# Ordering of the tensor engine's last window products against the vector engine's window adds, at the end of the edge loop of a GNN layer

A Trainium2 kernel in raw Bass, reviewed for correctness before it was run.

## The reference

~~~python
import numpy as np
import jax
import jax.numpy as jnp
def _softmax(x, axis=-1):
    return jax.nn.softmax(x, axis=axis)
def _gelu(x):
    return jax.nn.gelu(x, approximate=True)
def _silu(x):
    return jax.nn.silu(x)
def _sigmoid(x):
    return jax.nn.sigmoid(x)
def _layernorm(x, axis=-1, eps=1e-05):
    m = jnp.mean(x, axis=axis, keepdims=True)
    v = jnp.var(x, axis=axis, keepdims=True)
    return (x - m) / jnp.sqrt(v + eps)
def _scatter_add(tgt, idx, src, axis=0):
    return tgt.at[idx].add(src)
def _segment_sum(src, seg, n):
    return jax.ops.segment_sum(src, seg, n)
kernel_name = 'mk_gnn_preln_d1_gnn_r8_0c8c36'
def setup_inputs(seed: int=0):
    np.random.seed(seed)
    _w = jnp.asarray
    def _rec_inputs():
        import jax
        import jax.numpy as jnp
        _gk = jax.random.key(seed)
        x = -0.0005121 + 1.001 * jax.random.normal(jax.random.fold_in(_gk, 1), (12500, 64), jnp.float32)
        src = jax.random.randint(jax.random.fold_in(_gk, 2), (200000,), 0, 12500, jnp.int32)
        dst = jnp.minimum((12500 * jax.random.uniform(jax.random.fold_in(_gk, 3), (200000,)) ** 2.0).astype(jnp.int32), 99999)
        _o = jnp.argsort(dst, stable=True)
        src = src[_o]
        dst = dst[_o]
        edge_attr_64 = 0.000189758 + 1.00013 * jax.random.normal(jax.random.fold_in(_gk, 12), (200000, 64), jnp.float32)
        return (x, src, dst, edge_attr_64)
    x, src, dst, edge_attr_64 = _rec_inputs()
    def _L0_gnn_setup():
        import jax, jax.numpy as jnp
        import numpy as np
        N, E, H, G = (6250, 100000, 64, 256)
        HID = 64
        EPS = 1e-05
        def _mk_mlp(key, n_in, n_out, hid=HID):
            ks = jax.random.split(key, 8)
            def lin(k, i, o):
                s = 1.0 / np.sqrt(i)
                return (jax.random.uniform(k, (i, o), jnp.float32, -s, s), jnp.zeros((o,), jnp.float32))
            w0, b0 = lin(ks[0], n_in, hid)
            w1, b1 = lin(ks[1], hid, hid)
            w2, b2 = lin(ks[2], hid, hid)
            g = jnp.ones((hid,), jnp.float32)
            be = jnp.zeros((hid,), jnp.float32)
            wo, bo = lin(ks[3], hid, n_out)
            return (w0, b0, w1, b1, w2, b2, g, be, wo, bo)
        def _mlp(h, w0, b0, w1, b1, w2, b2, g, be, wo, bo):
            h = jax.nn.relu(h @ w0 + b0)
            h = jax.nn.relu(h @ w1 + b1)
            h = jax.nn.relu(h @ w2 + b2)
            mu = jnp.mean(h, axis=-1, keepdims=True)
            var = jnp.mean(jnp.square(h - mu), axis=-1, keepdims=True)
            h = (h - mu) / jnp.sqrt(var + EPS) * g + be
            return h @ wo + bo
        key = jax.random.key(seed)
        ks = jax.random.split(key, 8)
        d = {}
        d['x'] = jax.random.normal(ks[0], (N, H), jnp.float32)
        d['edge_index'] = jax.random.randint(ks[1], (2, E), 0, N, dtype=jnp.int32)
        d['edge_attr'] = jax.random.normal(ks[2], (E, H), jnp.float32)
        d['u'] = jax.random.normal(ks[3], (G, H), jnp.float32)
        d['batch'] = jnp.sort(jax.random.randint(ks[4], (N,), 0, G, dtype=jnp.int32))
        p1 = _mk_mlp(ks[5], 2 * H, H)
        p2 = _mk_mlp(ks[6], 3 * H, H)
        names1 = ['w1_0', 'b1_0', 'w1_1', 'b1_1', 'w1_2', 'b1_2', 'g1', 'be1', 'w1_o', 'b1_o']
        names2 = ['w2_0', 'b2_0', 'w2_1', 'b2_1', 'w2_2', 'b2_2', 'g2', 'be2', 'w2_o', 'b2_o']
        for n, v in zip(names1, p1):
            d[n] = v
        for n, v in zip(names2, p2):
            d[n] = v
        return d
    _L0_gnn_all = _L0_gnn_setup()
    _L0_gnn_in = {k: v for k, v in _L0_gnn_all.items() if k in ('u', 'w1_0', 'b1_0', 'w1_1', 'b1_1', 'w1_2', 'b1_2', 'g1', 'be1', 'w1_o', 'b1_o', 'w2_0', 'b2_0', 'w2_1', 'b2_1', 'w2_2', 'b2_2', 'g2', 'be2', 'w2_o', 'b2_o')}
    del _L0_gnn_all
    return {'x': x, 'src': src, 'dst': dst, 'edge_attr_64': edge_attr_64, 'L0_gnn_u': _L0_gnn_in['u'], 'L0_gnn_w1_0': _L0_gnn_in['w1_0'], 'L0_gnn_b1_0': _L0_gnn_in['b1_0'], 'L0_gnn_w1_1': _L0_gnn_in['w1_1'], 'L0_gnn_b1_1': _L0_gnn_in['b1_1'], 'L0_gnn_w1_2': _L0_gnn_in['w1_2'], 'L0_gnn_b1_2': _L0_gnn_in['b1_2'], 'L0_gnn_g1': _L0_gnn_in['g1'], 'L0_gnn_be1': _L0_gnn_in['be1'], 'L0_gnn_w1_o': _L0_gnn_in['w1_o'], 'L0_gnn_b1_o': _L0_gnn_in['b1_o'], 'L0_gnn_w2_0': _L0_gnn_in['w2_0'], 'L0_gnn_b2_0': _L0_gnn_in['b2_0'], 'L0_gnn_w2_1': _L0_gnn_in['w2_1'], 'L0_gnn_b2_1': _L0_gnn_in['b2_1'], 'L0_gnn_w2_2': _L0_gnn_in['w2_2'], 'L0_gnn_b2_2': _L0_gnn_in['b2_2'], 'L0_gnn_g2': _L0_gnn_in['g2'], 'L0_gnn_be2': _L0_gnn_in['be2'], 'L0_gnn_w2_o': _L0_gnn_in['w2_o'], 'L0_gnn_b2_o': _L0_gnn_in['b2_o']}
def reference(x, src, dst, edge_attr_64, L0_gnn_u, L0_gnn_w1_0, L0_gnn_b1_0, L0_gnn_w1_1, L0_gnn_b1_1, L0_gnn_w1_2, L0_gnn_b1_2, L0_gnn_g1, L0_gnn_be1, L0_gnn_w1_o, L0_gnn_b1_o, L0_gnn_w2_0, L0_gnn_b2_0, L0_gnn_w2_1, L0_gnn_b2_1, L0_gnn_w2_2, L0_gnn_b2_2, L0_gnn_g2, L0_gnn_be2, L0_gnn_w2_o, L0_gnn_b2_o):
    import jax
    import jax.numpy as jnp
    def _L0_gnn_ref(x, edge_index, edge_attr, u, batch, w1_0, b1_0, w1_1, b1_1, w1_2, b1_2, g1, be1, w1_o, b1_o, w2_0, b2_0, w2_1, b2_1, w2_2, b2_2, g2, be2, w2_o, b2_o):
        import jax, jax.numpy as jnp
        import numpy as np
        N, E, H, G = (6250, 100000, 64, 256)
        HID = 64
        EPS = 1e-05
        def _mk_mlp(key, n_in, n_out, hid=HID):
            ks = jax.random.split(key, 8)
            def lin(k, i, o):
                s = 1.0 / np.sqrt(i)
                return (jax.random.uniform(k, (i, o), jnp.float32, -s, s), jnp.zeros((o,), jnp.float32))
            w0, b0 = lin(ks[0], n_in, hid)
            w1, b1 = lin(ks[1], hid, hid)
            w2, b2 = lin(ks[2], hid, hid)
            g = jnp.ones((hid,), jnp.float32)
            be = jnp.zeros((hid,), jnp.float32)
            wo, bo = lin(ks[3], hid, n_out)
            return (w0, b0, w1, b1, w2, b2, g, be, wo, bo)
        def _mlp(h, w0, b0, w1, b1, w2, b2, g, be, wo, bo):
            h = jax.nn.relu(h @ w0 + b0)
            h = jax.nn.relu(h @ w1 + b1)
            h = jax.nn.relu(h @ w2 + b2)
            mu = jnp.mean(h, axis=-1, keepdims=True)
            var = jnp.mean(jnp.square(h - mu), axis=-1, keepdims=True)
            h = (h - mu) / jnp.sqrt(var + EPS) * g + be
            return h @ wo + bo
        row, col = (edge_index[0], edge_index[1])
        msg = jnp.concatenate([x[row], edge_attr], axis=1)
        msg = _mlp(msg, w1_0, b1_0, w1_1, b1_1, w1_2, b1_2, g1, be1, w1_o, b1_o)
        agg = jax.ops.segment_sum(msg, col, num_segments=x.shape[0])
        h = jnp.concatenate([x, agg, u[batch]], axis=1)
        return x + _mlp(h, w2_0, b2_0, w2_1, b2_1, w2_2, b2_2, g2, be2, w2_o, b2_o)
    edge_index = jnp.stack([src, dst])
    batch0 = jnp.zeros((12500,), jnp.int32)
    h = jnp.maximum(_layernorm(x, axis=-1), 0.0)
    x = x + _L0_gnn_ref(h, edge_index, edge_attr_64, L0_gnn_u, batch0, L0_gnn_w1_0, L0_gnn_b1_0, L0_gnn_w1_1, L0_gnn_b1_1, L0_gnn_w1_2, L0_gnn_b1_2, L0_gnn_g1, L0_gnn_be1, L0_gnn_w1_o, L0_gnn_b1_o, L0_gnn_w2_0, L0_gnn_b2_0, L0_gnn_w2_1, L0_gnn_b2_1, L0_gnn_w2_2, L0_gnn_b2_2, L0_gnn_g2, L0_gnn_be2, L0_gnn_w2_o, L0_gnn_b2_o)
    return x
_drawn_inputs = setup_inputs
def setup_inputs(seed=0):
    import zlib
    import numpy as np
    out = dict(_drawn_inputs(seed))
    spreads = {'L0_gnn_b1_0': (0.0, 0.1),
     'L0_gnn_b1_1': (0.0, 0.1),
     'L0_gnn_b1_2': (0.0, 0.1),
     'L0_gnn_g1': (1.0, 0.2),
     'L0_gnn_be1': (0.0, 0.1),
     'L0_gnn_b1_o': (0.0, 0.1),
     'L0_gnn_b2_0': (0.0, 0.367),
     'L0_gnn_b2_1': (0.0, 0.1),
     'L0_gnn_b2_2': (0.0, 0.1),
     'L0_gnn_g2': (1.0, 0.2),
     'L0_gnn_be2': (0.0, 0.1),
     'L0_gnn_b2_o': (0.0, 0.1)}
    factors = {}
    for name, (base, spread) in spreads.items():
        noise = np.random.default_rng([zlib.crc32(name.encode()), seed]).standard_normal(out[name].shape)
        drawn = base * np.exp(spread * noise) if base else spread * noise
        out[name] = jnp.asarray(drawn.astype(out[name].dtype))
    for name, factor in factors.items():
        out[name] = (out[name] * factor).astype(out[name].dtype)
    return out
~~~

## The kernel before

This version failed with a data race:

~~~text
PsumBankConflict: PSUM bank conflict (core 0): PE WRITE(agg) and the earlier DVE READ(agg) both use PSUM bank 5, partitions 0-31, and nothing orders them: the earlier instruction is DVE instruction #7151 and engine PE is only synchronized with DVE instructions through #7149. Two engines may not access one 2048-byte PSUM bank within the same 32-partition quadrant at the same time, reads included and whether or not their bytes overlap (here partitions 0-63 on DVE and 0-63 on PE): the bank is one single-ported RAM per partition and the hardware does not arbitrate. On trn2 the NEFF runs to completion and NRT reports TRAINIUM_NC_ERROR_TYPE_PSUM_COLLISION (NRT_EXEC_COMPLETED_WITH_ERR, code 1004), a colliding read can return corrupted data and a colliding Activation or DVE write is mostly dropped; measured for every pairing of a PE write, an Activation read or write and a DVE read or write in one block, clean across quadrants and across banks. Order the two with a semaphore wait, or put them on different banks. (neuron-cc's scheduler fences such pairs, in a pass concourse does not run; Tile serializes the accesses to each PSUM bank.)
Prior Instruction I-2188 : DVE TensorTensor out=[dt.float32@node_in_set:R[DVE_tmp_2191][[13376, 64], [1, 64]]] in=[dt.float32@node_in_set:R[DVE_tmp_2191][[13376, 64], [1, 64]], dt.float32@agg_set+64:[[512, 64], [1, 64]]] op=AluOpType.add  update:S[s_add]++1
[cut]
~~~

Parts that the change does not touch are left out, as marked.

~~~python
import concourse.bass as bass
from concourse import mybir
from contextlib import ExitStack
def weight_columns():
    at, c = {}, 0
    for name, n in (("l0h", 128), ("l0e", 128), ("l1", 128), ("l2", 128), ("bias1", 3), ("n1", 128), ("n2", 128),
                    ("l0", 64), ("n0", 64), ("w1o", 64), ("w2a", 64), ("w2u", 64), ("w2o", 64), ("bias2", 3),
                    ("col", 6), ("bo", 64)):
        at[name] = (c, n)
        c += n
    return at, c
def gnn_layer(nc, x, src, dst, edge_attr, packed, out):
    f32, i32 = mybir.dt.float32, mybir.dt.int32
    ALU, ACT, AX = mybir.AluOpType, mybir.ActivationFunctionType, mybir.AxisListType
    P = 128
    N, H = x.shape
    E = src.shape[0]
    EPS = 1e-5
    TILES = 8
    HALF = TILES // 2
    GROUP = TILES * P
    CHUNK = 2 * P
    CPG = GROUP // CHUNK
    WIN = 64
    GROUPS = 2 * -(-E // (2 * GROUP))
    FULL = E // GROUP
    assert FULL == GROUPS - 1 and E % 2 == 0 and GROUPS >= 6
    CHUNKS = GROUPS * CPG
    CBLK = -(-CHUNKS // P)
    NODES = HALF * P
    NBLK = -(-N // NODES)
    LASTP = (N - (NBLK - 1) * NODES) // HALF
    assert (N - (NBLK - 1) * NODES) % HALF == 0 and NBLK > 1
    PAIRS = -(-NBLK // 2)
    NBE = 2 * PAIRS
    AGGW = NBE * NODES + WIN
    NPT = HALF // 2
    PARTS = 2 * NBE
    T0 = 4
    assert GROUPS > PARTS + 9
    PAD = -float(1 << 22)
    SLOW = 64
    assert E % SLOW == 0
    REALC = -(-E // CHUNK)
    TAILC = REALC - FULL * CPG
    TABK = -(-CBLK // 2)
    TABS = 2 * TABK
    NATS = sum(1 for n in (E // (P * CHUNK), E % (P * CHUNK) // CHUNK, E % CHUNK) if n)
    WC = 4
    XSTEP = -(-(NBLK - 1) // 6)
    XPIECES = [(b, min(b + XSTEP, NBLK - 1)) for b in range(0, NBLK - 1, XSTEP)]
    AT, COLS = weight_columns()
    ALLT = NPT + 2 * TILES
    NODE_T, RAW_T, OUT_T = 0, NPT, NPT + TILES
    ZSPLIT = AGGW * 2 // 5 // 64 * 64
    OUTS = [sum(16 * ((min(2 * q + 2, NBLK) - 2 * q > (2 * q + 2 >= NBLK)) + (2 * q + 2 >= NBLK))
                for q in range(PAIRS) if q % 2 == k) for k in range(2)]
    ctx = ExitStack()
    with ctx:
        def sb(name, shape, dt=f32):
            return ctx.enter_context(nc.sbuf_tensor(name, shape, dt))
        def sem(name):
            return ctx.enter_context(nc.semaphore(name))
# ... lines 64 to 113 left out
        def bank(name):
            return ctx.enter_context(nc.psum_tensor(name, [P, 512], f32))
        ps_ta, ps_tb, ps_l0, ps_l1, ps_l2, ps_agg = (bank(n) for n in ("ta", "tb", "l0", "l1", "l2", "agg"))
        ps_t2 = [bank("t2a"), bank("t2b")]
        AW = CPG * WIN
# ... lines 119 to 152 left out
        s_agg = sem("s_agg")
        s_add = sem("s_add")
        s_dve = sem("s_dve")
        s_st = sem("s_st")
# ... lines 157 to 177 left out
        def chunks_in(g):
            return TAILC if isinstance(g, int) and g == GROUPS - 1 else CPG
        def span(i):
            if not isinstance(i, int) or i >= T0:
                return NODE_T, ALLT
            return RAW_T, ALLT if i > 0 else OUT_T
# ... lines 184 to 203 left out
        def _(sp):
# ... lines 205 to 222 left out
            for g in range(2):
                sp.dma_start(rows[:, g, 1, :, :].rearrange("p (c t) d -> p c (t d)", t=2),
                             attr_rows(g * GROUP, CPG, P)).then_inc(s_attr[g], 16)
            sp.wait_ge(s_zero, 1)
            with nc.allow_non_contiguous_dma("one value of each chunk"):
                sp.dma_start(base_row[0:1, 0:REALC],
                             dst.rearrange("(o e) -> o e", o=1)[:, 0:(REALC - 1) * CHUNK + 1:CHUNK]).then_inc(s_base, 16)
            def load_attr(g, k):
                sp.wait_ge(s_trb, g - 1)
                sp.dma_start(rows[:, k, 1, :, :].rearrange("p (c t) d -> p c (t d)", t=2),
                             attr_rows(g * GROUP, CPG, P)).then_inc(s_attr[k], 16)
            def load_x(pieces):
                for b0, b1 in pieces:
# ... lines 236 to 337 left out
        def _(act):
# ... lines 339 to 344 left out
            for n in range(TABS):
# ... lines 346 to 349 left out
                act.activation(tab[:, b0 * P:b1 * P, :].rearrange("p (b c) t -> p b t c", c=P),
                               ps_tab[n % 7][:, 0:(b1 - b0) * 2 * P].rearrange("p (b t c) -> p b t c", t=2, c=P),
                               ACT.Copy).then_inc(s_tabc, 1)
            def edge_iter(i, k, opens, mid, late, nodes, after):
                if mid:
                    act.wait_ge(s_l2, i)
                    c = chunks_in(i - 1) * P
                    act.activation(h2[:, 0:c], ps_l2[:, 0:c], ACT.Relu, bias=bias1[:, 2:3]).then_inc(s_h2, 1)
                n = chunks_in(i) * P
                if opens:
                    act.wait_ge(s_tra, i + 1)
                    act.activation(xT[:, 0:n], ps_ta[:, 0:n], ACT.Copy).then_inc(s_xa, 1)
                if late:
# ... lines 363 to 366 left out
                    last.then_inc(s_cen, 1)
                if opens:
                    act.wait_ge(s_l0, i + 1)
                    act.activation(h0[:, 0:n], ps_l0[:, 0:n], ACT.Relu, bias=bias1[:, 0:1]).then_inc(s_h0, 1)
                if opens or mid:
                    act.wait_ge(s_var, i + 2)
                    root_step(P, *span(i)).then_inc(s_root, 1)
                if after:
                    act.wait_ge(s_trb, i + 2)
                    c = chunks_in(i + 1) * P
                    act.activation(xT[:, GROUP // 2:GROUP // 2 + c], ps_tb[:, 0:c], ACT.Copy).then_inc(s_xb, 1)
                if nodes is not None:
                    act.wait_ge(s_hT, i - T0)
                    act.activation(node_in[H:P, bass.ds(nodes * NODES, NODES)]
                                   .rearrange("d (p t) -> d t p", t=HALF)[:, (1 - k) * NPT:(2 - k) * NPT, :],
                                   ps_agg[H:P, 0:NPT * P].rearrange("d (t p) -> d t p", p=P), ACT.Copy).then_inc(s_hTc, 1)
                if opens:
                    act.wait_ge(s_l1, i + 1)
                    act.activation(h1[:, 0:n], ps_l1[:, 0:n], ACT.Relu, bias=bias1[:, 1:2]).then_inc(s_h1, 1)
# ... lines 386 to 443 left out
        def _(dve):
# ... lines 445 to 479 left out
            nc.vector.tensor_copy(bo_all[:, :], ps_agg[:, 384:384 + H]).then_inc(s_wc, 1)
            base_regs = [dve.alloc_register(f"window_base{c}") for c in range(CPG)]
            def edge_iter(i, k, gathered, stage, mid, agg, nodes):
                j = 1 - k
                lo, hi = span(i)
                raws, outs = 2 * chunks_in(i + 1), 2 * chunks_in(i - 1)
                if agg:
                    a = i - 2
                    dve.reg_load(base_regs, base_row[0:1, bass.ds(a * CPG, CPG)])
                    bases = [dve.snap(reg, min_val=0, max_val=N - 1) for reg in base_regs]
                def add_window(c):
                    if agg and c < chunks_in(i - 2):
                        if agg > 1 or c:
                            dve.wait_ge(s_add, a * CPG + c)
                        win = node_in[0:H, bass.ds(bases[c], WIN)]
                        nc.vector.tensor_tensor(win, win, ps_agg[0:H, k * AW + c * WIN:k * AW + (c + 1) * WIN],
                                                ALU.add).then_inc(s_add, 1)
                base = i * 8 + 8
                if gathered is not None:
                    dve.wait_ge(s_gath[j], gathered)
                    for q in range(raws):
                        last = nc.vector.bn_stats(bn[:, RAW_T + q, :], raw[:, j, q, :])
                if nodes is not None:
                    xb = xn[:, bass.ds(nodes * NPT, NPT), :]
                    for q in range(NPT):
                        last = nc.vector.bn_stats(bn[:, NODE_T + q, :], xb[:, q, :])
                if mid:
                    dve.wait_ge(s_t2, i)
                    ps = ps_t2[j][:, :].rearrange("p (q d) -> p q d", d=H)
                    for q in range(outs):
                        last = nc.vector.bn_stats(bn[:, OUT_T + q, :], ps[:, q, :])
                stats = gathered is not None or mid
                b, s = bn[:, lo:hi, :], st[:, :, lo:hi]
                if stats:
                    last.then_inc(s_st, 1)
                if mid:
                    nc.vector.tensor_tensor(
                        onehot[:, j, 0:outs, :], iota[:, :].unsqueeze(1).to_broadcast([P, outs, WIN]),
                        dst_tab[:, bass.ds(i * CPG - CPG, chunks_in(i - 1)), :].rearrange("p c t -> p (c t)").unsqueeze(2)
                        .to_broadcast([P, outs, WIN]), ALU.is_equal).then_inc(s_oh, 1)
                if stats:
# ... lines 521 to 526 left out
                if stage:
                    nc.vector.tensor_copy(idx[:, j, :], src_tab[:, bass.ds(i * CPG + 3 * CPG, CPG), :]
                                          .rearrange("p c t -> p (c t)"))
                if stats:
                    dve.wait_ge(s_st, base + 3)
                    var_step(P, lo, hi).then_inc(s_var, 1)
                if gathered is not None:
                    nc.vector.tensor_tensor(rows[:, j, 0, 0:raws, :], raw[:, j, 0:raws, :],
                                            st[:, 1, RAW_T:RAW_T + raws].unsqueeze(2).to_broadcast([P, raws, H]),
                                            ALU.subtract).then_inc(s_free[j], 1)
                if nodes is not None:
                    nc.vector.tensor_tensor(hs[:, k, :, :], xb, st[:, 1, NODE_T:RAW_T].unsqueeze(2)
                                            .to_broadcast([P, NPT, H]), ALU.subtract)
                between = not (isinstance(i, int) and i == GROUPS)
                if agg and between:
                    dve.wait_ge(s_agg, i - 1)
                if stats:
                    dve.wait_ge(s_root, i + 2)
                    nc.vector.reciprocal(s[:, 5, :], s[:, 5, :]).then_inc(s_st, 1)
                    if between:
                        add_window(0)
                    dve.wait_ge(s_st, base + 4)
                    nc.vector.tensor_tensor(s[:, 6, :], s[:, 5, :], s[:, 5, :], ALU.mult).then_inc(s_st, 1)
                    if between:
                        add_window(1)
                    dve.wait_ge(s_st, base + 5)
                    nc.vector.scalar_tensor_tensor(s[:, 6, :], s[:, 4, :], EPS, s[:, 6, :], ALU.add, ALU.mult).then_inc(s_st, 1)
                    if between:
                        add_window(2)
                    dve.wait_ge(s_st, base + 6)
                    nc.vector.tensor_scalar(s[:, 6, :], s[:, 6, :], -0.5, 1.5, ALU.mult, ALU.add).then_inc(s_st, 1)
                    if between:
                        add_window(3)
                    dve.wait_ge(s_st, base + 7)
                    nc.vector.tensor_tensor(rstd[:, k, lo:hi], s[:, 5, :], s[:, 6, :], ALU.mult).then_inc(s_st, 1)
                    dve.wait_ge(s_st, base + 8)
                else:
                    for c in range(CPG):
                        add_window(c)
                if mid:
                    nc.vector.scalar_tensor_tensor(shift[:, k, :], st[:, 1, OUT_T:ALLT], -1.0, rstd[:, k, OUT_T:ALLT],
                                                   ALU.mult, ALU.mult).then_inc(s_rd, 1)
                if not between:
                    dve.wait_ge(s_agg, i - 1)
                    for c in range(CPG):
                        add_window(c)
                if gathered is not None:
                    nc.vector.scalar_tensor_tensor(rows[:, j, 0, 0:raws, :], rows[:, j, 0, 0:raws, :], 0.0,
                                                   rstd[:, k, RAW_T:RAW_T + raws].unsqueeze(2).to_broadcast([P, raws, H]),
                                                   ALU.max, ALU.mult).then_inc(s_norm, 1)
                if nodes is not None:
                    nc.vector.scalar_tensor_tensor(hs[:, k, :, :], hs[:, k, :, :], 0.0,
                                                   rstd[:, k, NODE_T:RAW_T].unsqueeze(2).to_broadcast([P, NPT, H]),
                                                   ALU.max, ALU.mult).then_inc(s_ln, 1)
                    dve.wait_ge(s_ln, i + 1 - T0)
                    nc.vector.tensor_tensor(xb, xb, hs[:, k, :, :], ALU.add).then_inc(s_xs, 1)
            GV = 16 * TILES
            dve.wait_ge(s_tabc, TABK)
            edge_iter(-1, 1, GV, True, False, 0, None)
            edge_iter(0, 0, GV, True, False, 0, None)
            dve.wait_ge(s_natf, 2)
            d = natf[:, 1, :, :].rearrange("p b e -> p (b e)")
            real = nat[:, 1, :, :].rearrange("p b e -> p (b e)").bitcast(f32)
            link(nc.vector.tensor_reduce(bad[:, 0:1], d, AX.X, ALU.max))
            edge_iter(1, 1, 2 * GV, True, True, 0, None)
            link(nc.vector.scalar_tensor_tensor(real, d, PAD / 2, d, ALU.is_gt, ALU.mult))
            dve.wait_ge(s_zero, 3)
            dve.wait_ge(s_zeroa, 1)
            dve.wait_ge(s_base, 16)
            edge_iter(2, 0, 2 * GV, True, True, 1, None)
            link(nc.vector.tensor_reduce(bad[:, 1:2], real, AX.X, ALU.min))
            link(nc.vector.tensor_scalar(bad[:, 2:3], bad[:, 0:1], float(WIN - 1), None, ALU.is_gt))
            nc.vector.scalar_tensor_tensor(bad[:, 2:3], bad[:, 1:2], 0.0, bad[:, 2:3],
                                           ALU.is_lt, ALU.max).then_inc(s_bad, 1)
            edge_iter(3, 1, 3 * GV, True, True, 2, None)
            dve.wait_ge(s_x, 16 * (len(XPIECES) + 1))
            with dve.Fori(2, PARTS // 2 + 2) as n:
                edge_iter(n * 2, 0, n * GV + GV, True, True, 2, n * 2 - 4)
                edge_iter(n * 2 + 1, 1, n * GV + 2 * GV, True, True, 2, n * 2 - 3)
            with dve.Fori(PARTS // 2 + 2, GROUPS // 2 - 2) as n:
                edge_iter(n * 2, 0, n * GV + GV, True, True, 2, None)
                edge_iter(n * 2 + 1, 1, n * GV + 2 * GV, True, True, 2, None)
            n = GROUPS // 2
            dve.wait_ge(s_flag, 1)
            f = dve.value_load(flag[0:1, 0:1], min_val=0, max_val=P)
            edge_iter(GROUPS - 4, 0, (n - 1) * GV, True, True, 2, None)
            edge_iter(GROUPS - 3, 1, n * GV, False, True, 2, None)
            edge_iter(GROUPS - 2, 0, (n - 1) * GV + 32 * TAILC, False, True, 2, None)
            edge_iter(GROUPS - 1, 1, None, False, True, 2, None)
            edge_iter(GROUPS, 0, None, False, True, 2, None)
            edge_iter(GROUPS + 1, 1, None, False, False, 2, None)
            dve.wait_ge(s_add, REALC)
            with dve.If(f > 0):
                dve.memset(node_in[0:H, :], 0.0).then_inc(s_fz, 1)
                dve.wait_ge(s_fz, 1)
                dve.sem_inc(s_fd, 1)
                dve.sem_inc(s_fadd, 1)
                with dve.Fori(1, E // SLOW + 1) as v:
                    step = [0]
                    def link(ins):
                        step[0] += 1
                        ins.then_inc(s_fs, 1)
                        dve.wait_ge(s_fs, v * 16 - 16 + step[0])
                    dve.wait_ge(s_fg, v * 16)
                    link(nc.vector.bn_stats(bn[0:SLOW, 0, :], slow_raw[:, :]))
                    mean_steps(link, SLOW, 0, 1)
                    nc.vector.tensor_scalar(slow_rows[:, 0, :], slow_raw[:, :], st[0:SLOW, 1, 0:1], None, ALU.subtract)
                    var_step(SLOW, 0, 1).then_inc(s_fvar, 1)
                    dve.wait_ge(s_froot, v * 2 - 1)
                    rstd_steps(link, SLOW, 0, 1, 0)
                    nc.vector.tensor_scalar(slow_rows[:, 0, :], slow_rows[:, 0, :], 0.0, rstd[0:SLOW, 0, 0:1],
                                            ALU.max, ALU.mult).then_inc(s_frow, 1)
                    dve.wait_ge(s_fU, v)
                    link(nc.vector.bn_stats(bn[0:SLOW, 0, :], ps_t2[0][0:SLOW, 0:H]))
                    mean_steps(link, SLOW, 0, 1)
                    nc.vector.tensor_scalar(slow_cen[:, :], ps_t2[0][0:SLOW, 0:H], st[0:SLOW, 1, 0:1], None, ALU.subtract)
                    var_step(SLOW, 0, 1).then_inc(s_fvar, 1)
                    dve.wait_ge(s_froot, v * 2)
                    rstd_steps(link, SLOW, 0, 1, 0)
                    nc.vector.scalar_tensor_tensor(slow_cen[:, H - 1:H], st[0:SLOW, 4, 0:1], EPS,
                                                   rstd[0:SLOW, 0, 0:1], ALU.add, ALU.mult)
                    nc.vector.tensor_scalar(slow_diag[:, :], ident[0:SLOW, 0:SLOW], rstd[0:SLOW, 0, 0:1],
                                            None, ALU.mult).then_inc(s_frd, 1)
                    dve.wait_ge(s_fm, v)
                    nc.vector.tensor_copy(slow_msg[:, :], ps_tb[0:H, 0:SLOW]).then_inc(s_fc, 1)
                    dve.wait_ge(s_fz, 1)
                    dve.wait_ge(s_fc, v)
                    with dve.Fori(0, SLOW) as e:
                        node = dve.value_load(slow_dst[0:1, bass.ds(e, 1)], min_val=0, max_val=N - 1)
                        dve.wait_ge(s_fadd, v * SLOW + e - (SLOW - 1))
                        c = node_in[0:H, bass.ds(node, 1)]
                        nc.vector.tensor_tensor(c, c, slow_msg[:, bass.ds(e, 1)], ALU.add).then_inc(s_fadd, 1)
                    dve.wait_ge(s_fadd, v * SLOW + 1)
                    dve.sem_inc(s_fd, 1)
            dve.sem_inc(s_sums, 1)
            for q in range(PAIRS):
                step = [0]
                def link(ins):
                    step[0] += 1
                    ins.then_inc(s_nst, 1)
                    dve.wait_ge(s_nst, q * 8 + step[0])
                dve.wait_ge(s_nt, q + 1)
                ps = ps_t2[0][:, :].rearrange("p (k h d) -> p (k h) d", h=2, d=H)
                for t in range(TILES):
                    last = nc.vector.bn_stats(bn[:, t, :], ps[:, t, :])
                link(last)
                mean_steps(link, P, 0, TILES)
                var_step(P, 0, TILES).then_inc(s_nvar, 1)
                dve.wait_ge(s_nroot, q + 1)
                rstd_steps(link, P, 0, TILES, q % 2)
                dve.wait_ge(s_no, q + 1)
                if q >= 2:
                    dve.wait_ge(s_out[q % 2], 16 * (q // 2))
                po = (ps_ta, ps_tb)[q % 2][:, :].rearrange("p (t h d) -> p t h d", h=2, d=H)
                nc.vector.tensor_tensor(res[:, q % 2, :, :].rearrange("p (h t) d -> p t h d", h=2), po,
                                        rstd[:, q % 2, 0:TILES].rearrange("p (t h) -> p t h", h=2).unsqueeze(3)
                                        .to_broadcast([P, HALF, 2, H]), ALU.mult).then_inc(s_nscaled, 1)
        @block.tensor
        def _(pe):
            pe.wait_ge(s_const, 1)
            for n in range(TABS):
                k, q = divmod(n, TABK)
                if q == 0:
                    pe.wait_ge(s_natf, k + 1)
                if n >= 7:
                    pe.wait_ge(s_tabc, n - 6)
                for b in range(2 * q, min(2 * q + 2, CBLK)):
                    for t in range(2):
                        o = (b - 2 * q) * 2 * P + t * P
                        last = pe.transpose(ps_tab[n % 7][:, o:o + P],
                                            natf[:, k, b, :].rearrange("c (p t) -> c t p", t=2)[:, t, :], ident[:, :])
                last.then_inc(s_tabp, 1)
            pe.wait_ge(s_w, 16)
            pe.wait_ge(s_wc, 1)
            pe.matmul(ps_agg[0:H, 0:H], w1o_s[:, :], lnw[:, 0, :], start=True, stop=True).then_inc(s_wp, 1)
            pe.wait_ge(s_wc, 2)
            pe.matmul(ps_agg[0:H, 64:64 + H], lnw[:, 1, :], w2a_s[:, :], start=True, stop=True)
            pe.matmul(ps_agg[0:H, 128:129], w2u_s[:, :], col[:, 3:4], start=True, stop=True)
            pe.matmul(ps_agg[H:P, 128:129], w2u_s[:, :], col[:, 3:4], start=True, stop=True)
            pe.matmul(ps_agg[0:1, 256:256 + H], col[:, 5:6], w2o_s[:, :], start=True, stop=True).then_inc(s_wp, 1)
            pe.wait_ge(s_wc, 3)
            pe.matmul(ps_agg[0:H, 320:320 + H], lnw[:, 2, :], w2o_s[:, :], start=True, stop=True)
            pe.matmul(ps_agg[H:P, 320:320 + H], lnw[:, 2, :], w2o_s[:, :], start=True, stop=True)
            pe.matmul(ps_agg[:, 384:384 + H], one_row[:, :], bo_row[:, :], start=True, stop=True).then_inc(s_wp, 1)
            pe.wait_ge(s_wc, WC)
            pe.wait_ge(s_tabc, TABS)
            def attrs_turned(g, k, attrs):
                pe.wait_ge(s_attr[k], attrs)
                for c in range(chunks_in(g)):
                    last = pe.transpose(ps_tb[:, c * P:(c + 1) * P],
                                        rows[:, k, 1, 2 * c:2 * c + 2, :].rearrange("p t d -> p (t d)"), ident[:, :])
                last.then_inc(s_trb, 1)
            def edge_iter(i, k, opens, mid, agg, attrs, nodes):
                if mid:
                    pe.wait_ge(s_h1, i)
                    m = chunks_in(i - 1) * P
                    pe.matmul(ps_l2[:, 0:m], wl2[:, :], h1[:, 0:m], start=True, stop=True).then_inc(s_l2, 1)
                n = chunks_in(i) * P
                if opens:
                    pe.wait_ge(s_norm, i + 1)
                    for c in range(chunks_in(i)):
                        last = pe.transpose(ps_ta[:, c * P:(c + 1) * P],
                                            rows[:, k, 0, 2 * c:2 * c + 2, :].rearrange("p t d -> p (t d)"), ident[:, :])
                    last.then_inc(s_tra, 1)
                if mid:
                    pe.wait_ge(s_h2, i)
                    for t in range(chunks_in(i - 1)):
                        last = pe.transpose(ps_t2[1 - k][:, t * P:(t + 1) * P], h2[:, t * P:(t + 1) * P], ident[:, :])
                    last.then_inc(s_t2, 1)
                if opens:
                    pe.wait_ge(s_xb, i + 1)
                    pe.matmul(ps_l0[:, 0:n], wl0e[:, :], xT[:, GROUP // 2:GROUP // 2 + n], start=True, stop=False)
                    pe.wait_ge(s_xa, i + 1)
                    pe.matmul(ps_l0[:, 0:n], wl0h[:, :], xT[:, 0:n], start=False, stop=True).then_inc(s_l0, 1)
                if attrs is not None:
                    attrs_turned(i + 1, 1 - k, attrs)
                if agg:
                    pe.wait_ge(s_cen, i - 1)
                    pe.wait_ge(s_oh, i - 1)
                    for c in range(chunks_in(i - 2)):
                        for t in range(2):
                            o = k * AW + c * WIN
                            last = pe.matmul(ps_agg[0:H, o:o + WIN], cen[:, k, 2 * c + t, :],
                                             onehot[:, k, 2 * c + t, :], start=(t == 0), stop=(t == 1))
                    last.then_inc(s_agg, 1)
                if nodes:
                    pe.wait_ge(s_ln, i - T0)
                    for t in range(NPT):
                        last = pe.matmul(ps_agg[H:P, t * P:(t + 1) * P], hs[:, 1 - k, t, :], ident[:, :],
                                         start=True, stop=True)
                    last.then_inc(s_hT, 1)
                if opens:
                    pe.wait_ge(s_h0, i + 1)
                    pe.matmul(ps_l1[:, 0:n], wl1[:, :], h0[:, 0:n], start=True, stop=True).then_inc(s_l1, 1)
            attrs_turned(0, 0, 16)
            edge_iter(0, 0, True, False, False, 16, False)
            edge_iter(1, 1, True, True, False, 32, False)
            for i in (2, 3, 4):
                edge_iter(i, i % 2, True, True, True, 16 * ((i + 1) // 2 + 1), False)
            with pe.Fori(2, PARTS // 2 + 2) as n:
                edge_iter(n * 2 + 1, 1, True, True, True, n * 16 + 32, True)
                edge_iter(n * 2 + 2, 0, True, True, True, n * 16 + 32, True)
            pe.wait_ge(s_bad, 1)
            pe.wait_ge(s_hTc, PARTS)
            pe.matmul(ps_agg[H:H + 1, 0:1], bad[:, 2:3], ones[:, :], start=True, stop=True).then_inc(s_flagp, 1)
            with pe.Fori(PARTS // 2 + 2, GROUPS // 2 - 2) as n:
                edge_iter(n * 2 + 1, 1, True, True, True, n * 16 + 32, False)
                edge_iter(n * 2 + 2, 0, True, True, True, n * 16 + 32, False)
            n = GROUPS // 2
            pe.wait_ge(s_flag, 1)
            f = pe.value_load(flag[0:1, 0:1], min_val=0, max_val=P)
            edge_iter(GROUPS - 3, 1, True, True, True, n * 16, False)
            edge_iter(GROUPS - 2, 0, True, True, True, n * 16 - 16 + 16 * TAILC, False)
            edge_iter(GROUPS - 1, 1, True, True, True, None, False)
            edge_iter(GROUPS, 0, False, True, True, None, False)
            edge_iter(GROUPS + 1, 1, False, False, True, None, False)
            with pe.If(f > 0):
                with pe.Fori(1, E // SLOW + 1) as v:
                    pe.wait_ge(s_fz, 1)
                    pe.wait_ge(s_frow, v)
                    pe.transpose(ps_ta[:, 0:SLOW], slow_rows[:, :, :].rearrange("p k d -> p (k d)"),
                                 ident[0:SLOW, 0:SLOW]).then_inc(s_fT, 1)
                    pe.wait_ge(s_fz, 1)
                    pe.wait_ge(s_fx, v)
                    pe.matmul(ps_l0[0:H, 0:SLOW], wl0[:, :], xT[:, 0:SLOW], start=True, stop=True).then_inc(s_fl[0], 1)
                    for k, (ps, w, h) in enumerate(((ps_l1, wl1, h0), (ps_l2, wl2, h1))):
                        pe.wait_ge(s_fz, 1)
                        pe.wait_ge(s_fh[k], v)
                        pe.matmul(ps[0:H, 0:SLOW], w[0:H, 0:H], h[0:H, 0:SLOW], start=True, stop=True).then_inc(s_fl[k + 1], 1)
                    pe.wait_ge(s_fz, 1)
                    pe.wait_ge(s_fh[2], v)
                    pe.transpose(ps_t2[0][0:SLOW, 0:H], h2[0:H, 0:SLOW], ident[0:H, 0:H]).then_inc(s_fU, 1)
                    pe.wait_ge(s_fz, 1)
                    pe.wait_ge(s_frd, v)
                    pe.matmul(ps_tb[0:H, 0:SLOW], slow_cen[:, :], slow_diag[:, :], start=True, stop=True).then_inc(s_fm, 1)
            pe.wait_ge(s_sums, 1)
            hv = h2[:, :].rearrange("d (p t) -> d t p", t=HALF)
            for q in range(PAIRS + 1):
                if q < PAIRS:
                    c0 = 2 * q * NODES
                    if q:
                        pe.wait_ge(s_nh0, q)
                    for h in range(2):
                        last = pe.matmul(ps_l0[h * H:(h + 1) * H, :], wn0[:, :],
                                         node_in[:, c0 + h * NODES:c0 + (h + 1) * NODES], start=True, stop=True)
                    last.then_inc(s_n0, 1)
                if q:
                    pe.wait_ge(s_nh1, q)
                    if q > 1:
                        pe.wait_ge(s_nh2, q - 1)
                    pe.matmul(ps_l2[:, :], wn2[:, :], h1[:, :], start=True, stop=True).then_inc(s_n2, 1)
                if q < PAIRS:
                    pe.wait_ge(s_nh0, q + 1)
                    if q:
                        pe.wait_ge(s_nh1, q)
                    pe.matmul(ps_l1[:, :], wn1[:, :], h0[:, :], start=True, stop=True).then_inc(s_n1, 1)
                if q:
                    pe.wait_ge(s_nh2, q)
                    if q > 1:
                        pe.wait_ge(s_nvar, q - 1)
                    for t in range(HALF):
                        last = pe.transpose(ps_t2[0][:, t * P:(t + 1) * P], hv[:, t, :], ident[:, :])
                    last.then_inc(s_nt, 1)
                    if q > 2:
                        pe.wait_ge(s_nscaled, q - 2)
                    for t in range(HALF):
                        last = pe.matmul((ps_ta, ps_tb)[(q - 1) % 2][:, t * P:(t + 1) * P], hv[:, t, :], wno[:, :],
                                         start=True, stop=True)
                    last.then_inc(s_no, 1)
def pack_weights(wt):
    import numpy as _np
    at, cols = weight_columns()
    packed = _np.zeros((128, cols), _np.float32)
    def place(name, row, a, col=0):
        a = a.reshape(a.shape[0], -1)
        c = at[name][0] + col
        packed[row:row + a.shape[0], c:c + a.shape[1]] = a
    w1_0, w2_0 = wt["w1_0"], wt["w2_0"]
    for lo in (0, 64):
        for name, a in (("l0h", w1_0[:64]), ("l0e", w1_0[64:]), ("l1", wt["w1_1"]), ("l2", wt["w1_2"]),
                        ("n1", wt["w2_1"]), ("n2", wt["w2_2"])):
            place(name, lo, a, lo)
        for k in range(3):
            place("bias1", lo, wt[f"b1_{k}"], k)
            place("bias2", lo, wt[f"b2_{k}"], k)
    place("l0", 0, w1_0)
    place("n0", 64, w2_0[:64])
    place("w2a", 0, w2_0[64:128])
    place("w2u", 0, w2_0[128:])
    place("w1o", 0, wt["w1_o"])
    place("w2o", 0, wt["w2_o"])
    for k, a in enumerate((wt["g1"], wt["be1"], wt["b1_o"], wt["u"][0], wt["g2"], wt["be2"])):
        place("col", 0, a, k)
    place("bo", 0, wt["b2_o"].reshape(1, 64))
    return packed
def kernel(**inputs):
    import numpy as _np
    import concourse.bacc as _bacc
    from concourse import mybir as _mybir
    from concourse.bass_utils import run_bass_kernel_spmd as _run
    nc = _bacc.Bacc("TRN2", target_bir_lowering=False, num_devices=1)
    arrays, args = {}, []
    given = {"x": inputs["x"], "src": inputs["src"], "dst": inputs["dst"], "edge_attr": inputs["edge_attr_64"],
             "weights": pack_weights({n[7:]: _np.asarray(a) for n, a in inputs.items() if n.startswith("L0_gnn_")})}
    for name, a in given.items():
        a = _np.ascontiguousarray(a)
        arrays[f"in_{name}_dram"] = a
        args.append(nc.dram_tensor(f"in_{name}_dram", a.shape, _mybir.dt.from_np(a.dtype), kind="ExternalInput").ap())
    shape = tuple(inputs['x'].shape)
    out = nc.dram_tensor("out_0_dram", shape, _mybir.dt.float32, kind="ExternalOutput").ap()
    gnn_layer(nc, *args, out)
    r = _run(nc, [arrays], core_ids=[0])
    return r.results[0]["out_0_dram"]
~~~

## The change

The edge loop sums messages per 64-node window on the tensor engine into one PSUM bank, split into two halves of 256 columns, and the vector engine adds each window into `node_in`. In the trip `i == GROUPS` the vector engine does its window adds after it has published `shift`, so that the last message groups can proceed sooner. The change makes the tensor engine wait, in the closing trip only, until every window of the full groups has been added, so that its last products do not enter the bank while it is being read.

~~~diff
--- before.py
+++ after.py
@@ -742,8 +742,10 @@
                     attrs_turned(i + 1, 1 - k, attrs)
                 if agg:
                     pe.wait_ge(s_cen, i - 1)
                     pe.wait_ge(s_oh, i - 1)
+                    if not opens and not mid:
+                        pe.wait_ge(s_add, FULL * CPG)
                     for c in range(chunks_in(i - 2)):
                         for t in range(2):
                             o = k * AW + c * WIN
                             last = pe.matmul(ps_agg[0:H, o:o + WIN], cen[:, k, 2 * c + t, :],
~~~

## The check

The check is the build for the chip, then a run in the instruction-level simulator with its race detector on. The run must end, and the outputs must be finite and agree with the reference within bounds. The ways it can end:

A. it passes
B. a data race: two accesses to the same memory (SBUF, PSUM or DRAM) that nothing orders, a PSUM bank conflict among them
C. a semaphore race: a wait that different increments can meet, or an increment or clear that is not ordered with a wait and can change what the wait sees
D. deadlock or hang: instructions wait on each other for ever, whether the build finds the cycle, the simulator stops, or the run times out
E. NaN or inf turns up in an output or on the way
F. wrong values: finite, but they differ from the reference by more than the check allows
G. a read of memory that was never written or still holds another tile's data, or an access out of bounds
H. the build refuses the kernel: no space, an operand or instruction that the hardware rules do not allow, or a check of the builder such as low-precision accumulation
I. the chip stops the program with an error

## The review, before the run

Sizes: E = 200000 and GROUP = 1024 give GROUPS = 196, FULL = 195, CPG = 4, REALC = 782 and TAILC = 2. In PE and DVE trip `i`, `agg` concerns group `i - 2`. Both column halves of `ps_agg` share one bank, so any PE write to partitions 0-63 must be ordered against any DVE read there.

**What ordered the bank before.** PE trip `i` waits `s_cen >= i - 1`. The ScalarE side is partly cut, but centring needs `shift`, which DVE trip `i - 1` publishes through `s_rd`. In most trips `add_window` is called between the rstd steps, before `shift`, so `s_cen` also covers the adds of trip `i - 1`. For trips that open a group, `s_norm >= i + 1` covers them a second time.

**The hole.** `between` is false only at `i == GROUPS`. There the adds of group 194 (k = 0) follow the `shift` instruction. PE trip 197 then writes group 195 at columns 256 and up, with only `shift` of trip 196 behind it. The reported read at `agg_set+64` is window 1 of the k = 0 half, which fits this place.

**The new wait.** `if not opens and not mid` is true for one call only, `edge_iter(GROUPS + 1, 1, False, False, True, None, False)`. Trip 196 has `mid` true, and every earlier call with `agg` has both flags true. The wait is not traced into any `Fori` body.

**Count.** Each window add increments `s_add` by 1, and no other increment of it is visible. Groups 0 to 194 contribute 195 × 4 = 780, which equals `FULL * CPG`. The two tail adds bring it to 782, which is the DVE's later `dve.wait_ge(s_add, REALC)`. Value 780 therefore means exactly that the fourth add of group 194 has completed. The adds form a chain through `dve.wait_ge(s_add, a * CPG + c)`, so no other set of increments can satisfy the wait.

**Deadlock.** DVE trip 196 needs `s_t2 >= 196`, `s_root >= 198` and `s_agg >= 195`. PE trip 196 supplies `s_t2` and `s_agg`, before the new wait in PE order. `s_root` comes from ScalarE after `s_var = 198`, which DVE posts in the same trip before its adds. DVE trip 197 waits `s_agg >= 196`, which PE posts after its new wait. There is no cycle.

**The neighbouring trip.** PE trip 196 has `opens` false, so it lacks `s_norm`. It is covered by `s_cen >= 195`, hence by `shift` of DVE trip 195, where `between` is true and the adds come first.

**The other half of the bank.** ScalarE reads and the flag matmul use partitions 64-127, which are different quadrants. PE writes nothing to `ps_agg` after trip 197 on the normal path.

**Handover to the node phase.** `s_sums` is raised after DVE has seen `s_add >= 782`, so `node_in` sums are complete. PE has already waited on `s_h1`, `s_h2` and `s_cen`, so `ps_l0`, `ps_l1`, `ps_l2` and `ps_t2` are free.

- `ps_t2[0]` is reused behind `pe.wait_ge(s_nvar, q - 1)`, after the previous pair's statistics were read.
- `ps_ta` and `ps_tb` alternate behind `pe.wait_ge(s_nscaled, q - 2)`, correct for two banks.
- `res` alternates behind `s_out[q % 2]`, at 16 per earlier pair of that parity.

**Fallback branch.** The sparsest nodes get about 8 edges each, so a 256-edge chunk spans about 32 nodes and well under 64. The flag should be 0 and the slow branch untaken.

**Bounds and numerics.** AGGW = 26 × 512 + 64 = 13376 leaves room for a window starting at N - 1. The change alters no arithmetic and no operand.

**Least trust.** The earlier run stopped just before the node phase, so its cut ScalarE and DMA code has no run behind it here. The visible waits of that phase close correctly.

Chances: A 0.87, B 0.05, C 0.02, D 0.02, E 0.005, F 0.02, G 0.005, H 0.005, I 0.005.

Forecast: A

## The result

The version passed the check.

## Why

The two runs differ by one wait, so they decide the main point. Without it, the run stopped on a PE write to `ps_agg` against a DVE read at `agg_set+64`, with PE synchronized only through DVE #7149 while the read was #7151. With it, the check passes.

**Which pair it was.** Offset 64 is `k * AW + c * WIN` with k = 0 and c = 1, so an even DVE trip. The only even trip whose adds follow `shift` is 196, where `between` is false because `i == GROUPS`. In PE trip 197 `opens` and `mid` are both false, so its only waits before the window products are on `s_cen` and `s_oh`. The message shows that these did not reach the read. The half with k = 1 starts at column 256, but the bank is shared, so disjoint columns did not help.

**What orders it now.** `pe.wait_ge(s_add, FULL * CPG)` stands before the products. FULL is 195 and CPG is 4, so the threshold is 780. Groups 0 to 193 give 776 by the end of DVE trip 195, and the four adds of group 194 in trip 196 give 780. Each of those adds first executes `dve.wait_ge(s_add, a * CPG + c)`, so 780 cannot be met early.

**Slips in the number (not run).**
- A threshold of 779 would leave the last add of group 194 free to meet the write.
- `REALC`, 782, would hang. PE trip 197 would stand at the new wait, ahead of its own `last.then_inc(s_agg, 1)`. DVE trip 197 stands at `dve.wait_ge(s_agg, i - 1)`, which needs 196, ahead of the two tail adds that lift `s_add` to 782. Each would wait for the other.

**Slip in the condition (not run).** With `if not opens` alone, PE trip 196 would also wait for 780. It would stand there before it posts the 195th `s_agg`. DVE trip 196 stands at its own `s_agg` wait for 195, before the adds that take `s_add` from 776 to 780. That is a hang too.

**The trips that need no new wait.** In PE trip 196 the earlier adds are those of DVE trip 195. There `between` is true and `mid` is true, so the adds precede `shift`, and centring for `s_cen >= 195` uses it. PE trips up to 195 also wait `pe.wait_ge(s_norm, i + 1)`, whose producer follows the adds in DVE order. The ScalarE lines that would tie `s_cen` to `s_rd` are cut; the passing run shows that PE trip 196 is ordered after those adds, not which signal carries the order.

**Accumulation in the shared bank.** Each window's two products run with `c` outside and `t` inside, so one group closes before the next `start=(t == 0)`. The Trainium skill's PSUM page says that a starting matmul clears the written-bits of the whole bank in its quadrants. Swapping the two loops would make the second product of the earlier windows overwrite instead of add (not run).

**Not settled.** Neither run shows which DVE instruction was #7149. Nothing shown says whether the fallback under `dve.If(f > 0)` was entered. The sparsest nodes have about 8 edges each, so a chunk of 256 edges spans about 32 nodes, and it was probably skipped.

## On a chip

The pass shows the bank's accesses ordered in the simulator's model. A run on a chip would still have to confirm that no `PSUM_COLLISION` is raised, which the Trainium skill's PSUM page describes as error 1004 with possibly wrong data. That page also says an increment attached to an engine instruction fires on its completion, which supports the new wait on `s_add`; no chip run is shown.

## The review in hindsight

The review was right, and the deciding step was the count: "Value 780 therefore means exactly that the fourth add of group 194 has completed." It tied the threshold to the chained adds. It then checked the other direction, that DVE trip 196 can reach its adds without anything PE posts after the new wait.

It also located the uncovered pair from the offset in the message and from the `between` flag, and it looked at PE trip 196, the one neighbouring trip that also lacks the `s_norm` wait. That check mattered, because a second hole there would have made the added wait insufficient.

It left the loop order of the window products unexamined, although every `start=True` there touches the written-bits of a shared bank. The order is correct, so nothing was missed in the outcome. The claim that `s_cen` depends on `s_rd` rested on cut lines, and the review said that this part was partly cut.

## What to carry to other kernels

When a peeled closing trip moves a bank's reads later than the signal on which the next writer relies, list for that trip every wait the writer still executes and find which one is posted after the last read. Guard PSUM by bank and quadrant, because two engines' accesses to disjoint columns of one bank still conflict within a quadrant. When adding a wait to close such a hole, count the semaphore at that point in both directions: too low leaves the last read free, and too high can ask for increments that depend on the waiter itself.
